# A change to a kernel

A Trainium2 kernel in raw Bass. Each change is traced through the code before it is run; then its result is given, and at the end why.

## The inputs

From the reference program:

~~~python
kernel_name = 'mk_decoder_postln_d1_seqx_r2_0a5fe8'
~~~

The reference program's inputs, by name, type and shape:

~~~text
x: float32 [16, 256, 512]
ctx_1024: float32 [16, 256, 512]
L0_attn_norm_w: float32 [512]
L0_attn_in_proj_w: float32 [2320, 512]
L0_attn_conv_w: float32 [1280, 4]
L0_attn_conv_b: float32 [1280]
L0_attn_dt_bias: float32 [16]
L0_attn_A_log: float32 [16]
L0_attn_D: float32 [16]
L0_attn_ssm_norm_w: float32 [1024]
L0_attn_out_proj_w: float32 [512, 1024]
L0_attn_post_norm_w: float32 [512]
L0_attn_gate_w: float32 [1376, 512]
L0_attn_up_w: float32 [1376, 512]
L0_attn_down_w: float32 [512, 1376]
L0_xattn_Wq: float32 [512, 512]
L0_xattn_bq: float32 [512]
L0_xattn_Wk: float32 [512, 512]
L0_xattn_bk: float32 [512]
L0_xattn_Wv: float32 [512, 512]
L0_xattn_bv: float32 [512]
L0_xattn_Wo: float32 [512, 512]
L0_xattn_bo: float32 [512]
L0_ffn_w1: float32 [2048, 512]
L0_ffn_b1: float32 [2048]
L0_ffn_w2: float32 [512, 2048]
L0_ffn_b2: float32 [512]
~~~

## The kernel

This version passes the check below. Parts that the changes do not touch are left out, as marked.

~~~python
import concourse.bass as bass
from concourse import mybir
from contextlib import ExitStack
F32 = mybir.dt.float32
F32R = mybir.dt.float32r
F16 = mybir.dt.float16
F8 = mybir.dt.float8e4
ALU = mybir.AluOpType
ACT = mybir.ActivationFunctionType
AX = mybir.AxisListType
P = 128
BATCH, SEQ, DM = 16, 256, 512
TOK = BATCH * SEQ
NT = 512
NP = TOK // NT
TT = NT // P
KD = DM // P
DI, NST, HD = 1024, 128, 64
NH = DI // HD
KI = DI // P
# ... lines 21 to 27 left out
AH, AD = 16, 32
# ... lines 29 to 31 left out
def at(eng, sem, value):
    if isinstance(value, int) and value <= 0:
        return
    eng.wait_ge(sem, value)
def wait_count(eng, sem, value, count, step):
    if isinstance(value, int):
        eng.wait_ge(sem, value)
    else:
        eng.wait_ge(sem, count)
        eng.reg_add(count, count, step)
def step_0(i):
    return isinstance(i, int) and i == 0
# ... lines 44 to 50 left out
def mm3(nc, out, l_hi, l_lo, r_hi, r_lo, first, last):
    nc.tensor.matmul(out, l_hi, r_hi, start=first, stop=False)
    nc.tensor.matmul(out, l_hi, r_lo, start=False, stop=False)
    return nc.tensor.matmul(out, l_lo, r_hi, start=False, stop=last)
class Counts:
# ... lines 56 to 62 stand in the diff
        self.smalls = self.his = self.los = self.dves = 0
        self.loads = [0] * self.SLOTS
    def stage(self, smalls, dves):
        self.smalls += 16 * smalls
        self.dves += dves
        return self.smalls, self.dves - dves
# ... lines 69 to 85 left out
class Shared:
    def __init__(self, nc, sem):
# ... lines 88 to 90 left out
        self.u_hi, self.u_lo = sb("u_hi", [P, KD, NT], F32R), sb("u_lo", [P, KD, NT], F32R)
# ... lines 92 to 99 left out
        self.s = {k: sem(f"sh_{k}") for k in "xf sq r0 r un T uhi ulo".split()}
# ... lines 101 to 103 left out
class Weights:
    def __init__(self, nc, su, slots, pieces, slot_of, pool_from=None):
        self.nc, self.su, self.pieces = nc, su, []
        self.load_next = self.act_next = self.dve_next = 0
        self.pool_next = pool_from
        last = {}
        for n, (src, hi, lo, scale) in enumerate(pieces):
            slot = slot_of(n)
            su.loads[slot] += 16
            p = dict(src=src, hi=hi, lo=lo, scale=scale, slot=slot, loaded=su.loads[slot], before=last.get(slot))
# ... lines 114 to 124 stand in the diff
            staged = slots[slot][0:hi.shape[0], 0:cols]
            if len(hi.shape) == 3:
                staged = staged.rearrange("p (k e) -> p k e", k=hi.shape[1])
            p["staged"] = staged
            self.pieces.append(p)
            last[slot] = n
    def lows(self, n=-1):
        return self.pieces[n]["lo_at"]
    def highs(self, n=-1):
        return self.pieces[n]["hi_at"]
    def load(self, sp, upto):
        for p in self.pieces[self.load_next:upto]:
            if p["before"] is not None:
                before = self.pieces[p["before"]]
                if before["lo"] is None:
                    sp.wait_ge(*before["hi_at"])
                else:
                    sp.wait_ge(*before["lo_at"])
            sp.dma_start(p["staged"], p["src"]).then_inc(self.su.load[p["slot"]], 16)
# ... lines 144 to 151 stand in the diff
        self.act_next = max(self.act_next, upto)
    def low(self, dve, upto):
        for p in self.pieces[self.dve_next:upto]:
            if p["lo"] is None or p["by_pool"]:
                continue
            dve.wait_ge(*p["hi_at"])
            hi = p["hi"].bitcast(F32)
            if p["scale"] is None:
                ins = self.nc.vector.tensor_tensor(p["lo"], p["staged"], hi, ALU.subtract)
            else:
                ins = self.nc.vector.scalar_tensor_tensor(p["lo"], p["staged"], p["scale"], hi, ALU.mult, ALU.subtract)
            ins.then_inc(self.su.lo, 1)
        self.dve_next = max(self.dve_next, upto)
# ... lines 165 to 174 stand in the diff
MX_COLS = (("eye0", NT), ("norm_w", KD), ("ssm_w", KI), ("conv_w", NCONV * DCONV), ("conv_b", NCONV),
           ("d_col", KI), ("dt_bias", TT * NH), ("a_log", TT * NH), ("sel_dt", NH))
GM_COLS = (("post_w", KD),)
AT_COLS = (("bq", HG), ("bk", HG), ("bv", DM), ("bo", DM), ("qscale", 1))
QM_COLS = (("b1", KF), ("b2", DM))
# ... lines 180 to 189 left out
def stage_mixer(nc, sem, su, sh, ps, x, h1, inp):
    me = Stage()
    CW = P // KD
    smalls, dve_0 = su.stage(smalls=4, dves=10)
# ... lines 194 to 199 left out
    wout_hi, wout_lo = sb("wout_hi", [P, KI, DM], F32R), sb("wout_lo", [P, KI, DM], F32R)
    sb.start(SEG[3])
    g_hi = [sb(f"g_hi{r}", [P, NT], F32R) for r in range(2)]
    g_lo = [sb(f"g_lo{r}", [P, NT], F32R) for r in range(2)]
# ... lines 204 to 208 left out
    zs = [sb(f"zs{r}", [P, NT]) for r in range(2)]
# ... lines 210 to 230 left out
    eye0, norm_w, ssm_w, conv_b, d_col, sel_dt = (part[n] for n in ("eye0", "norm_w", "ssm_w", "conv_b", "d_col", "sel_dt"))
# ... lines 232 to 234 left out
    xf, u_hi, u_lo, ident, eps, mhalf, junk, ms, rs0, rs = (
        sh.xf, sh.u_hi, sh.u_lo, sh.ident, sh.rms_eps, sh.mhalf, sh.junk, sh.ms, sh.rs0, sh.rs)
    Y, BC, MISC = ps[4], ps[5:7], ps[7]
    CB = [ps[5], ps[6]] + [ps[n % 4] for n in range(2, NCONV)]
# ... lines 239 to 241 left out
        return wx_hi, wx_lo, slice(o - DI, e - DI)
    wi = inp["in_wT"].rearrange("(k p) e -> k p e", p=P)
    wo = inp["out_wT"].rearrange("(k p) e -> k p e", p=P)
    pieces = []
# ... lines 246 to 260 stand in the diff
    me.s = s
    OUT = (2, 3, 0, 1)
    def ahead(i):
        return isinstance(i, int) and i == NP - 1
    CH = [8, 9] + list(range(KI))
    def turned(i, k):
        return ps[k] if step_0(i) else BC[k % 2]
    def x_bank(c):
        return ps[2 + c] if c < 2 else MISC
    def sync(sp):
        xs, hs = tokens(x), tokens(h1)
        def main(i):
# ... lines 273 to 278 left out
            if final(i):
                sp.wait_ge(s["sl"], NCONV * NP)
                sp.wait_ge(s["G"], NP)
                me.nxt.wt.load(sp, 4)
                sp.wait_ge(s["g"], KI * i + 4)
                me.nxt.wt.load(sp, 12)
# ... lines 285 to 288 left out
        sp.dma_start(cols[:, :], inp["mx_cols"]).then_inc(su.small, 16)
        sp.dma_start(ident[:, :], inp["ident"]).then_inc(su.small, 16)
        sp.dma_start(sel_f[:, :], inp["sel"]).then_inc(su.small, 16)
        sp.dma_start(sh.post_w[:, :], inp["gm_cols"]).then_inc(su.small, 16)
        wt.load(sp, len(pieces))
        steps(sp, main)
    def scalar(act):
        A = nc.scalar.activation
        d = {k: v[:, :, :] for k, v in dts.items()}
        def square(i, t):
# ... lines 299 to 303 left out
            A(junk[:, :], xf[:, t, :], ACT.Square, scale=DM ** -0.5, accum_out=ms[:, t:t + 1]).then_inc(s["sq"], 1)
        def norm(i, t):
            act.wait_ge(s["r"], i + 1)
            A(xf[:, t, :], xf[:, t, :], ACT.Copy, scale=rs[:, t:t + 1]).then_inc(s["un"], 1)
        def split(i, k):
# ... lines 309 to 315 stand in the diff
            for t in range(2):
                norm(i, t)
            act.wait_ge(su.small, smalls)
            act.wait_ge(su.dve, dve_0 + 7)
            A(a_neg[:, :, :], a_log, ACT.Exp).then_inc(su.act, 1)
            wt.high(act, KD)
            for k in range(KD):
                split(i, k)
            wt.high(act, 2 * KD)
        def tap(i, n):
# ... lines 326 to 328 left out
            A(cv[n % 2][:, :], CB[n][:, :], ACT.Identity, scale=conv_w[:, c, 3:4],
              bias=conv_b[:, c:c + 1]).then_inc(s["tap"], 1)
        def silu(i, n):
            c = CH[n]
            act.wait_ge(s["cv"], 3 * NCONV * i + 3 * (n + 1))
            if n == 0:
                at(act, s["G"], i)
# ... lines 336 to 340 left out
            A(dst, cv[n % 2][:, :], ACT.Silu).then_inc(s["sl"], 1)
        def zsilu(i, c):
            act.wait_ge(s["zp"], KI * i + c + 1)
            at(act, s["gs"], 2 * KI * i + 2 * c - 2)
            at(act, s["glo"], KI * i + c - 1)
            A(zs[c % 2][:, :], MISC[:, :], ACT.Silu).then_inc(s["z"], 1)
        def take_dt(i):
            act.wait_ge(s["dtp"], i + 1)
            A(cT[:, :], MISC[:, :], ACT.Copy).then_inc(s["dtc"], 1)
        def exp_ln(i):
            act.wait_ge(s["nab"], i + 1)
            A(d["ee"], d["nab"], ACT.Exp).then_inc(s["ee"], 1)
            act.wait_ge(s["u"], i + 1)
            A(d["ln"], d["u"], ACT.Ln).then_inc(s["ln"], 1)
        def scale_out(i, n):
# ... lines 356 to 359 left out
            A(m0[t][:, :], ps[t][:, :], ACT.Copy, scale=rg[:, t:t + 1]).then_inc(s["ho"], 1)
        def main(i):
            if step_0(i):
                take_dt(i)
                wt.high(act, 3 * KD)
# ... lines 365 to 372 left out
            A(d["da"], d["dta"], ACT.Exp).then_inc(s["da"], 1)
            silu(i, 0)
            for n in range(2, NCONV - 1):
                if n == NCONV - 4:
                    act.wait_ge(s["G"], i + 1)
                    at(act, s["M"], 2 * NH * i)
                    A(g0[:, :], MISC[:, :], ACT.Copy).then_inc(s["Ge"], 1)
                    A(g1[:, :], BC[1][:, 0:NT // 2], ACT.Copy).then_inc(s["Ge"], 1)
                if n == NCONV - 2:
                    zsilu(i, 0)
                    silu(i, n - 1)
                    tap(i, n)
                else:
# ... lines 386 to 392 stand in the diff
                    if j == 0:
                        silu(i, NCONV - 2)
                else:
                    for k in range(KD):
                        split(i + 1, k)
                if j in (5, 6):
                    norm(i + 1, 2 * j - 10)
# ... lines 400 to 406 stand in the diff
                else:
                    at(act, s["acc"], 7 * i + j - 1)
                A(acc[:, :] if j == 0 else sq[:, :], zs[j % 2][:, :], ACT.Square).then_inc(s["gs"], 1)
                if j == 1:
                    silu(i, NCONV - 1)
                if j < TT:
                    square(i + 1, j)
                if final(i) and j >= 1:
                    me.nxt.wt.high(act, j if j <= 4 else 4 + 2 * max(j - 5, 0))
# ... lines 416 to 422 left out
    def gpsimd(pool):
        G = nc.gpsimd.tensor_tensor
        def first(i):
            at(pool, s["un"], TT * i)
            pool.wait_ge(s["sq"], TT * i + TT)
            G(rs0[:, :], ms[:, :], eps[:, :], ALU.add).then_inc(s["r0"], 1)
            pool.wait_ge(s["r0"], i + 1)
            G(rs[:, :], rs0[:, :], mhalf[:, :], ALU.pow).then_inc(s["r"], 1)
        def add_squares(i, j):
            pool.wait_ge(s["gs"], 2 * KI * i + 2 * j + 2)
            at(pool, s["acc"], 7 * i + j - 1)
# ... lines 434 to 440 stand in the diff
                pool.wait_ge(s["sc"], NH * i + h + 1)
                G(m0[h % 4][:, :], m0[h % 4][:, :], g0[:, :], ALU.mult).then_inc(s["M"], 1)
                G(m1[h % 4][:, :], m1[h % 4][:, :], g1[:, :], ALU.mult).then_inc(s["M"], 1)
                if h % 2 == 1 and h >= 5:
# ... lines 445 to 450 left out
            G(rg[:, :], v0[:, :], mhalf[:, :], ALU.pow).then_inc(s["rg"], 1)
            if not final(i):
                pool.wait_ge(s["xr"], 16 * i + 16)
            for n, t in () if final(i) else enumerate(OUT):
                pool.wait_ge(s["ho"], TT * i + n + 1)
                G(xr[:, t, :], xr[:, t, :], m0[t][:, :], ALU.add).then_inc(s["h1"], 1)
        pool.wait_ge(su.dve, dve_0 + 4)
        first(0)
        steps(pool, main)
    def vector(dve):
# ... lines 461 to 467 stand in the diff
            V.memset(sh.ln_eps[:, :], LN_EPS).then_inc(su.dve, 1)
            V.memset(ones[:, :], 1.0).then_inc(su.dve, 1)
            V.memset(sel[:, :].bitcast(F32), 0.0).then_inc(su.dve, 1)
            V.memset(daT[:, :].bitcast(F32), 0.0).then_inc(su.dve, 1)
            dve.wait_ge(su.small, smalls)
# ... lines 473 to 476 left out
            for t in range(2, TT):
                V.tensor_scalar(xf[:, t, :], xf[:, t, :], rs[:, t:t + 1], None, ALU.mult).then_inc(s["un"], 1)
            wt.low(dve, KD)
# ... lines 480 to 485 left out
            V.tensor_scalar(a_neg[:, :, :], a_neg[:, :, :], -1.0, None, ALU.mult).then_inc(su.dve, 1)
            wt.low(dve, 3 * KD)
        d = {k: v[:, :, :] for k, v in dts.items()}
        def conv(i, n):
            c = CH[n]
            dve.wait_ge(s["tap"], NCONV * i + n + 1)
            src = CB[n][:, :].rearrange("p (b t) -> p b t", b=2)
            dst = cv[n % 2][:, :].rearrange("p (b t) -> p b t", b=2)
            for back in range(1, DCONV):
                if back > 1:
                    dve.wait_ge(s["cv"], 3 * NCONV * i + 3 * n + back - 1)
                V.scalar_tensor_tensor(dst[:, :, back:SEQ], src[:, :, 0:SEQ - back], conv_w[:, c, 3 - back:4 - back],
                                       dst[:, :, back:SEQ], ALU.mult, ALU.add).then_inc(s["cv"], 1)
        def scan(i, h):
# ... lines 500 to 504 left out
            V.tensor_tensor_scan(m0[h % 4][:, :], bank[:, :], eye0[:, :], 0.0, ALU.mult, ALU.add)
            V.tensor_tensor_scan(m1[h % 4][:, 0:P], bank[:, P:SEQ], ident[:, :], 0.0, ALU.mult, ALU.add)
            V.tensor_tensor_scan(m1[h % 4][:, P:2 * P], bank[:, SEQ + P:2 * SEQ], ident[:, :], 0.0, ALU.mult,
                                 ALU.add).then_inc(s["sc"], 1)
        def scale_x(i, c):
            at(dve, s["y"], KI * i + c - 1)
            dve.wait_ge(s["xt"], KI * i + c + 1)
            V.tensor_tensor(xdt[c % 2][:, :, :].rearrange("p t (h e) -> p t h e", e=HD),
                            x_bank(c)[:, :].rearrange("p (t h e) -> p t h e", t=TT, e=HD),
                            dts["dt"][:, :, 2 * c:2 * c + 2].unsqueeze(3).to_broadcast([P, TT, 2, HD]),
                            ALU.mult).then_inc(s["xd"], 1)
# ... lines 516 to 523 stand in the diff
                            ALU.add).then_inc(s["a"], 1)
            dve.wait_ge(s["a"], i + 1)
            V.scalar_tensor_tensor(d["nab"], d["a"], -1.0, d["a"], ALU.mult, ALU.min).then_inc(s["nab"], 1)
        def dt_second(i):
            dve.wait_ge(s["ee"], i + 1)
            V.tensor_scalar(d["u"], d["ee"], 1.0, None, ALU.add).then_inc(s["u"], 1)
            dve.wait_ge(s["u"], i + 1)
            V.scalar_tensor_tensor(d["c"], d["u"], -1.0, d["ee"], ALU.add, ALU.subtract).then_inc(s["c"], 1)
            V.reciprocal(d["rec"], d["u"]).then_inc(s["rec"], 1)
        def dt_third(i):
            dve.wait_ge(s["c"], i + 1)
            dve.wait_ge(s["rec"], i + 1)
            V.tensor_tensor(d["c2"], d["c"], d["rec"], ALU.mult).then_inc(s["c2"], 1)
            dve.wait_ge(s["c2"], i + 1)
            dve.wait_ge(s["ln"], i + 1)
            V.tensor_tensor(d["sp"], d["ln"], d["c2"], ALU.subtract).then_inc(s["sp"], 1)
# ... lines 540 to 544 left out
            V.tensor_tensor(d["dta"], d["dt"], a_neg[:, :, :], ALU.mult).then_inc(s["dta"], 1)
        def main(i):
# ... lines 547 to 556 left out
            V.tensor_copy(da_hl[:, :, 0:NH], d["da"]).then_inc(s["dah"], 1)
            dve.wait_ge(s["dah"], i + 1)
            V.tensor_tensor(da_hl[:, :, NH:2 * NH], d["da"], da_hl[:, :, 0:NH].bitcast(F32),
                            ALU.subtract).then_inc(s["dal"], 1)
            for n in range(2, 5):
# ... lines 562 to 567 stand in the diff
            dve.wait_ge(s["dac"], 3 * i + 1)
            for b in range(2):
                V.memset(daT[0:2 * NH, SEQ * b:SEQ * b + 1].bitcast(F32), 0.0).then_inc(s["dac"], 1)
            for n in range(5, NCONV - 1):
                if n == 6:
                    scan(i, 0)
                elif n == NCONV - 2:
                    scan(i, 1)
# ... lines 576 to 585 stand in the diff
                if 0 < j < KI - 1:
                    scan(i, 2 * j + 2)
                if j == KI - 1:
                    split(i + 1, 0)
                    split(i + 1, 1)
# ... lines 591 to 593 left out
                V.scalar_tensor_tensor(xc[:, j, :], xc[:, j, :], d_col[:, j:j + 1], Y[:, :], ALU.mult,
# ... lines 595 to 599 left out
                V.tensor_tensor(zs[j % 2][:, :], xc[:, j, :], zs[j % 2][:, :], ALU.mult).then_inc(s["g"], 1)
# ... lines 601 to 603 left out
                if final(i) and 2 <= j <= 5:
                    me.nxt.wt.low(dve, j - 1)
# ... lines 606 to 608 left out
            if final(i):
                me.nxt.wt.low(dve, 8)
# ... lines 611 to 613 left out
            V.tensor_scalar(v0[:, :], Y[:, 0:TT], 1.0 / DI, RMS_EPS, ALU.mult, ALU.add).then_inc(s["sse"], 1)
# ... lines 615 to 620 left out
            for t in range(TT) if final(i) else ():
                V.scalar_tensor_tensor(xr[:, t, :], ps[t][:, :], rg[:, t:t + 1], xr[:, t, :], ALU.mult,
# ... lines 623 to 625 left out
    def tensor(pe):
        T = nc.tensor
        def turn(i, k):
            if k == 0:
                if step_0(i):
                    pe.wait_ge(su.small, smalls)
                pe.wait_ge(s["un"], TT * i + TT)
                at(pe, s["sc"], NH * i)
            elif k >= 2 and not step_0(i):
                pe.wait_ge(s["ulo"], KD * i + k - 1)
            for t in range(TT):
                last = T.transpose(turned(i, k)[:, P * t:P * t + P], xf[:, t, P * k:P * k + P], ident[:, :])
# ... lines 638 to 641 left out
        def project(bank, e, also=None):
            w_hi, w_lo, cut = win(e, e + P)
            for k in range(KD):
                if also is not None and k == KD - 1:
                    pe.wait_ge(*also)
                last = mm3(nc, bank[:, :], w_hi[:, k, cut], w_lo[:, k, cut],
                           u_hi[:, k, :], u_lo[:, k, :], k == 0, k == KD - 1)
# ... lines 649 to 699 left out
        def chunk_out(i, j, also=None):
# ... lines 701 to 704 left out
            pe.wait_ge(s["glo"], KI * i + j + 1)
            for t in range(TT):
                if also is not None and t == TT - 1:
                    pe.wait_ge(*also)
                last = mm3(nc, ps[t][:, :], g_hi[j % 2][:, P * t:P * t + P], g_lo[j % 2][:, P * t:P * t + P],
                           wout_hi[:, j, :], wout_lo[:, j, :], j == 0, j == KI - 1)
            last.then_inc(s["out"], 1)
        def dt_in(i):
            if step_0(i):
                pe.wait_ge(*wt.lows(KD - 1))
            pe.wait_ge(s["ulo"], KD * i + KD)
# ... lines 716 to 718 left out
            for u in (u_hi, u_lo):
                for k in range(KD):
                    last = T.matmul(MISC[CW * k:CW * (k + 1), :], w_dt[:, k, :], u[:, k, :].bitcast(F32), start=u is u_hi,
                                    stop=u is u_lo)
# ... lines 723 to 727 left out
        def main(i):
# ... lines 729 to 737 left out
            pe.wait_ge(s["dal"], i + 1)
# ... lines 739 to 750 left out
            last.then_inc(s["G"], 1)
# ... lines 752 to 803 left out
def residual_norm(nc, dve, s, i, r, stats, mv, rstd, out):
    residual_statistics(nc, dve, s, i, r, stats, mv)
    dve.wait_ge(s["rstd"], i + 1)
    for t in range(TT):
        nc.vector.tensor_scalar(out[:, t, :], r[:, t, :], mv[:, t, 0:1], rstd[:, t:t + 1], ALU.subtract,
                                ALU.mult).then_inc(s["ln"], 1)
# ... lines 810 to 815 left out
def stage_gated_mlp(nc, sem, su, sh, ps, prev, x, h1, x1, inp):
    me = Stage()
    smalls, dve_0 = su.stage(smalls=0, dves=0)
# ... lines 819 to 852 left out
    hf, u_hi, u_lo, ident, post_w, rms_eps, ln_eps, mhalf, junk, ms, rs0, rs = (
        sh.xf, sh.u_hi, sh.u_lo, sh.ident, sh.post_w, sh.rms_eps, sh.ln_eps, sh.mhalf, sh.junk, sh.ms, sh.rs0, sh.rs)
# ... lines 855 to 858 left out
    pieces, gu_done, dn_done = [], [], []
    for blk, (d0, d1) in enumerate(((0, 3), (3, 7), (7, KM))):
        o, e = BLK[blk]
        for way, name in enumerate(("gate_wT", "up_wT")):
            for k in range(KD):
                pieces.append((inp[name][P * k:P * k + P, o:e], gu_hi[blk][:, k, way, :], gu_lo[blk][:, k, way, :],
                               post_w[:, k:k + 1]))
        gu_done.append(len(pieces) - 1)
        for c in range(d0, d1):
            dn_done.append(len(pieces))
            pieces.append((inp["down_wT"][P * c:P * c + rows(c), :], dn_hi[c][0:rows(c), :], dn_lo[c][0:rows(c), :], None))
    me.wt = wt = Weights(nc, su, [r[:, t, :] for t in range(TT)] + [xr[:, t, :] for t in range(TT)], pieces,
                         lambda n: n % (2 * TT))
    def split_by(j):
        return min(len(pieces), (9, 12)[j] if j < 2 else 5 + 7 * j)
    B = NP
    names = "hr xr st gt up dn sg m mh ml hx res bn mv var rstd ln".split()
    s = {**sh.s, **{k: sem(f"gm_{k}") for k in names}}
    me.s = s
    def turned(k):
        return TB[k % 2]
# ... lines 880 to 882 left out
    def norm(dve, i, t):
        dve.wait_ge(s["rstd"], i + 1)
        nc.vector.tensor_scalar(r[:, t, :], r[:, t, :], mv[:, t, 0:1], rstd[:, t:t + 1], ALU.subtract,
                                ALU.mult).then_inc(s["ln"], 1)
    me.store, me.norm = store, norm
    def sync(sp):
        xs, hs, os = tokens(x), tokens(h1), tokens(x1)
        def main(i):
# ... lines 891 to 896 left out
            if final(i):
                me.nxt.load_small(sp)
                sp.wait_ge(s["hx"], TT * NP)
                me.nxt.wt.load(sp, 4)
# ... lines 901 to 903 left out
                me.nxt.wt.load(sp, 8)
                sp.wait_ge(s["ml"], KM * NP)
                me.nxt.wt.load(sp, 16)
            else:
                store(sp, i)
        wt.load(sp, len(pieces))
# ... lines 910 to 912 left out
    def scalar(act):
        A = nc.scalar.activation
        def stats_norm(i):
            act.wait_ge(s["xf"], 16 * (i + B) + 16)
            for t in range(TT):
                act.wait_ge(s["sq"], TT * (i + B) + t)
                A(junk[:, :], hf[:, t, :], ACT.Square, scale=DM ** -0.5, accum_out=ms[:, t:t + 1]).then_inc(s["sq"], 1)
            act.wait_ge(s["r"], i + B + 1)
            for t in range(TT):
                A(hf[:, t, :], hf[:, t, :], ACT.Copy, scale=rs[:, t:t + 1]).then_inc(s["un"], 1)
        def split(i, k):
# ... lines 924 to 926 left out
            A(u_hi[:, k, :], turned(k)[:, :], ACT.Copy).then_inc(s["uhi"], 1)
        def silu(i, j):
# ... lines 929 to 931 left out
            A(sg[j % 2][0:n, :], GU[2 * j % 3][0:n, :], ACT.Silu).then_inc(s["sg"], 1)
        def high(i, j):
            n = rows(j)
            act.wait_ge(s["m"], KM * i + j + 1)
            at(act, s["dn"], KM * i + j - 1)
            A(m_hi[j % 2][0:n, :], m[j % 2][0:n, :], ACT.Copy).then_inc(s["mh"], 1)
        def main(i):
            if step_0(i):
                wt.high(act, split_by(0))
            silu(i, 0)
            for j in range(KM):
                if step_0(i):
# ... lines 944 to 947 left out
                    wt.high(act, split_by(j + 1))
# ... lines 949 to 953 left out
                high(i, j)
# ... lines 955 to 957 left out
                elif 5 <= j <= 8:
                    act.wait_ge(s["up"], KM * i + 4)
                    act.wait_ge(su.small, me.nxt.smalls)
                    me.nxt.wt.high(act, j - 4)
# ... lines 962 to 966 left out
            if final(i):
                me.nxt.context_high(act, 0, 2)
                me.nxt.context_high(act, 0, 3)
                me.nxt.wt.high(act, 8)
        steps(act, main)
    def gpsimd(pool):
        G = nc.gpsimd.tensor_tensor
        def first(i):
            pool.wait_ge(s["un"], TT * (i + B))
            pool.wait_ge(s["sq"], TT * (i + B) + TT)
            G(rs0[:, :], ms[:, :], rms_eps[:, :], ALU.add).then_inc(s["r0"], 1)
            pool.wait_ge(s["r0"], i + B + 1)
            G(rs[:, :], rs0[:, :], mhalf[:, :], ALU.pow).then_inc(s["r"], 1)
        def main(i):
            pool.wait_ge(s["xr"], 16 * i + 16)
            pool.wait_ge(s["hr"], 16 * i + 16)
            for t in range(TT):
                G(r[:, t, :], r[:, t, :], xr[:, t, :], ALU.add).then_inc(s["hx"], 1)
# ... lines 985 to 991 left out
    def vector(dve):
        V = nc.vector
        def split(i, k):
            dve.wait_ge(s["uhi"], KD * (i + B) + k + 1)
            V.tensor_tensor(u_lo[:, k, :], turned(k)[:, :], u_hi[:, k, :].bitcast(F32), ALU.subtract).then_inc(s["ulo"], 1)
        def product(i, j):
# ... lines 998 to 1002 left out
            V.tensor_tensor(m[j % 2][0:n, :], GU[(2 * j + 1) % 3][0:n, :], sg[j % 2][0:n, :], ALU.mult).then_inc(s["m"], 1)
        def low(i, j):
            n = rows(j)
            dve.wait_ge(s["mh"], KM * i + j + 1)
            V.tensor_tensor(m_lo[j % 2][0:n, :], m[j % 2][0:n, :], m_hi[j % 2][0:n, :].bitcast(F32),
                            ALU.subtract).then_inc(s["ml"], 1)
        def main(i):
            if step_0(i):
                wt.low(dve, split_by(0))
            for j in range(KM):
                product(i, j)
                if step_0(i):
                    if j == 2:
                        dve.wait_ge(prev.s["st"], 16 * NP)
                    wt.low(dve, split_by(j + 1))
# ... lines 1018 to 1020 left out
                low(i, j)
# ... lines 1022 to 1024 left out
                elif final(i) and 6 <= j <= 9:
                    me.nxt.wt.low(dve, j - 5)
            split(i + 1, 2)
            split(i + 1, 3)
            if final(i):
                me.nxt.wt.low(dve, 8)
# ... lines 1031 to 1039 left out
    def tensor(pe):
        T = nc.tensor
        def turn(i, k):
# ... lines 1043 to 1049 left out
            else:
                pe.wait_ge(s["ulo"], KD * (i + B) + k - 1)
            for t in range(TT):
                last_turn = T.transpose(turned(k)[:, P * t:P * t + P], hf[:, t, P * k:P * k + P], ident[:, :])
            last_turn.then_inc(s["T"], 1)
        def project(bank, way, j, n):
            hi, lo, cut = gu_hi[j // 4], gu_lo[j // 4], slice(P * (j % 4), P * (j % 4) + n)
            for k in range(KD):
                ins = mm3(nc, bank[0:n, :], hi[:, k, way, cut], lo[:, k, way, cut], u_hi[:, k, :], u_lo[:, k, :],
# ... lines 1059 to 1083 left out
        def main(i):
            pe.wait_ge(s["ulo"], KD * (i + B) + KD)
# ... lines 1086 to 1098 left out
def stage_attention(nc, sem, su, sh, ps, prev, x1, x2, inp):
    QS, SL = 8, 16
    me = Stage()
    smalls, dve_0 = su.stage(smalls=2, dves=4)
    me.smalls = smalls
# ... lines 1104 to 1116 left out
    weight_of("wo")
# ... lines 1118 to 1143 left out
    xf, u_hi, u_lo, ident, eps, mhalf = sh.xf, sh.u_hi, sh.u_lo, sh.ident, sh.ln_eps, sh.mhalf
    SC, PT, O, AB = ps[0:4], ps[4], ps[5], ps[6:8]
    B = 2 * NP
    pieces = []
    def weight(n, g):
        if n in ("wq", "wk"):
            e = slice(P * g, P * g + P)
            pieces.append((inp[f"{n}T"].rearrange("(k p) e -> p k e", p=P)[:, :, e], w[n][0][:, :, e], w[n][1][:, :, e],
                           qscale if n == "wq" else None))
        else:
            pieces.append((inp[f"{n}T"][P * g:P * g + P, :], w[n][0][:, g, :], w[n][1][:, g, :], None))
# ... lines 1155 to 1157 left out
    me.wt = wt = Weights(nc, su, [o[:, g, :] for g in range(HG)] + [t[:, :, :].rearrange("p t k -> p (t k)") for t in pr],
                         pieces, lambda n: n % 4 + 4 * (8 <= n < 12))
    names = ("cf xr st chi clo proj phi pout S nm e pt pte pv ou rinv rhi rlo rt rte rb on "
             "ohi olo hx res bn mv var rstd ln").split()
    s = {**sh.s, **{k: sem(f"at_{k}") for k in names}}
# ... lines 1163 to 1176 left out
    def before(i, slot, more=True):
# ... lines 1178 to 1193 left out
    def ahead(i, slot):
        return slot - NEXT if final(i) and slot >= NEXT else None
    def bank(i, slot):
        return EARLY[FIRST.index(slot) % 4] if isinstance(i, int) and i < 0 else AB[slot % 2]
    def turned(k):
        return AB[1 - k % 2]
    def load_small(sp):
        sp.dma_start(cols[:, :], inp["at_cols"]).then_inc(su.small, 16)
        sp.dma_start(sel_f[:, :], inp["sel4"]).then_inc(su.small, 16)
# ... lines 1203 to 1206 left out
    def context_high(act, i, k):
        act.wait_ge(s["cf"], 32 * i + 16 * (k // 2) + 16)
        at(act, s["proj"], 0 if step_0(i) else before(i - 1, FREE if isinstance(i, int) and i == 1 else 4) + 1)
        nc.scalar.activation(c_hi[:, k, :], cf[:, k % 2, :], ACT.Copy).then_inc(s["chi"], 1)
    def context_low(pool, i, k):
        pool.wait_ge(s["chi"], KD * i + k + 1)
        nc.gpsimd.tensor_tensor(c_lo[:, k, :], cf[:, k % 2, :], c_hi[:, k, :].bitcast(F32), ALU.subtract).then_inc(s["clo"], 1)
    def constants(dve):
        V = nc.vector
        V.memset(r_hl[:, :, :].bitcast(F32), 0.0).then_inc(su.dve, 1)
        V.memset(rT[:, :].bitcast(F32), 0.0).then_inc(su.dve, 1)
        dve.wait_ge(su.small, smalls)
        V.tensor_copy(sel[:, :, :].rearrange("p h m -> p (h m)"), sel_f[:, :]).then_inc(su.dve, 1)
        V.tensor_scalar(bq, bq, qscale, None, ALU.mult).then_inc(su.dve, 1)
# ... lines 1221 to 1253 left out
    def scalar(act):
        A = nc.scalar.activation
        def split_u(i, k):
            act.wait_ge(s["T"], KD * (i + B) + k + 1)
            A(u_hi[:, k, :], turned(k)[:, :], ACT.Copy).then_inc(s["uhi"], 1)
        def round_qk(i, slot):
# ... lines 1260 to 1264 left out
            A(dst[:, g, :], bank(i, slot)[:, :], ACT.Identity, bias=bias[:, g:g + 1]).then_inc(s["phi"], 1)
# ... lines 1266 to 1274 left out
        def take_rT(i, g):
            act.wait_ge(s["rt"], HG * i + g + 1)
            at(act, s["rb"], HG * i + g)
            A(rT[0:2 * AH, :], AB[1][0:2 * AH, :], ACT.Copy).then_inc(s["rte"], 1)
        def heads_out(i, g):
# ... lines 1280 to 1283 left out
            A(o[:, g, :], O[:, :], ACT.Copy).then_inc(s["ou"], 1)
        def round_out(i, g):
# ... lines 1286 to 1289 left out
            A(o_hi[:, g, :], o[:, g, :], ACT.Copy).then_inc(s["ohi"], 1)
        def main(i):
            more = not final(i)
            for n in range(QS):
# ... lines 1294 to 1325 left out
                if not more and n >= 3:
                    act.wait_ge(s["proj"], before(i, 4) + 1)
                    act.wait_ge(su.small, me.nxt.smalls)
                    me.nxt.wt.high(act, 2 * (n - 2))
        act.wait_ge(su.dve, dve_0 + 4)
        for n, slot in enumerate(FIRST):
# ... lines 1332 to 1338 left out
    def gpsimd(pool):
        G = nc.gpsimd.tensor_tensor
        def normed(i):
# ... lines 1342 to 1344 left out
            for t in range(TT):
                nc.gpsimd.tensor_scalar(r[:, t, :], r[:, t, :], mv[:, t, 0:1], rstd[:, t:t + 1], ALU.subtract,
                                        ALU.mult).then_inc(s["ln"], 1)
        def out_low(i, g):
            pool.wait_ge(s["ohi"], HG * i + g + 1)
            G(o_lo[:, g, :], o[:, g, :], o_hi[:, g, :].bitcast(F32), ALU.subtract).then_inc(s["olo"], 1)
        def main(i):
# ... lines 1352 to 1365 left out
            for t in range(TT):
                G(r[:, t, :], r[:, t, :], bo[:, :], ALU.add).then_inc(s["hx"], 1)
        pool.wait_ge(su.small, smalls)
# ... lines 1369 to 1371 left out
    def vector(dve):
        V = nc.vector
        def split_u(i, k):
            dve.wait_ge(s["uhi"], KD * (i + B) + k + 1)
            V.tensor_tensor(u_lo[:, k, :], turned(k)[:, :], u_hi[:, k, :].bitcast(F32), ALU.subtract).then_inc(s["ulo"], 1)
        def take(i, slot):
# ... lines 1378 to 1384 left out
            else:
                lo, hi, bias = (q_lo, q_hi, bq) if name == "q" else (k_lo, k_hi, bk)
                dve.wait_ge(s["phi"], rounded(i, slot) + 1)
                V.scalar_tensor_tensor(lo[:, g, :], bank(i, slot)[:, :], bias[:, g:g + 1], hi[:, g, :].bitcast(F32), ALU.add,
                                       ALU.subtract).then_inc(s["pout"], 1)
        def residual(i, t, src):
            dve.wait_ge(s["hx"], TT * i + t + 1)
            V.tensor_tensor(r[:, t, :], src[:, :], r[:, t, :], ALU.add).then_inc(s["pout"], 1)
# ... lines 1393 to 1408 left out
        def invert(i, g):
            hi = slice(4 * g, 4 * g + 4)
            dve.wait_ge(s["e"], 8 * QS * i + 16 * (g + 1))
            V.reciprocal(rinv[:, :, hi], sums[:, :, hi]).then_inc(s["rinv"], 1)
        def halves(i, g):
            hi, lo = slice(4 * g, 4 * g + 4), slice(AH + 4 * g, AH + 4 * g + 4)
            dve.wait_ge(s["rinv"], HG * i + g + 1)
            V.tensor_copy(r_hl[:, :, hi], rinv[:, :, hi]).then_inc(s["rhi"], 1)
            dve.wait_ge(s["rhi"], HG * i + g + 1)
            V.tensor_tensor(r_hl[:, :, lo], rinv[:, :, hi], r_hl[:, :, hi].bitcast(F32), ALU.subtract).then_inc(s["rlo"], 1)
        def normalise(i, g):
            dve.wait_ge(s["rb"], HG * i + g + 1)
            dve.wait_ge(s["ou"], HG * i + g + 1)
            V.tensor_tensor(o[:, g, :], AB[0][:, :], o[:, g, :], ALU.mult).then_inc(s["on"], 1)
# ... lines 1423 to 1469 left out
        for n, slot in enumerate(FIRST):
# ... lines 1471 to 1483 left out
    def tensor(pe):
# ... lines 1485 to 1491 left out
        def project(i, slot, half):
# ... lines 1493 to 1506 left out
            if name == "q" and g == 0:
                pe.wait_ge(s["ulo"], KD * (i + 1 + B) + 2 * half + 2)
# ... lines 1509 to 1511 left out
            hi, lo = {"q": (u_hi, u_lo), "k": (c_hi, c_lo), "v": (c_hi, c_lo), "o": (o_hi, o_lo)}[name]
# ... lines 1513 to 1564 left out
        def main(i):
            more = not final(i)
            for n in range(QS):
# ... lines 1568 to 1574 left out
                if has(i, 2 * n, more):
                    if n == 1 and not step_0(i):
                        pe.wait_ge(s["on"], HG * i)
                    elif n in (2, 4):
                        pe.wait_ge(s["ulo"], KD * (i + 1 + B) + n)
# ... lines 1580 to 1589 left out
                elif n % 2 == 0 and n > 0:
                    if ahead(i, 2 * n):
                        pe.wait_ge(me.nxt.s["h8"], ahead(i, 2 * n))
# ... lines 1593 to 1605 left out
                if has(i, 2 * n + 1, more):
                    if n == 0 and not step_0(i):
                        pe.wait_ge(s["rte"], HG * i)
                    elif n in TURN:
                        pe.wait_ge(s["ulo"], KD * (i + 1 + B) + n)
# ... lines 1611 to 1618 left out
                if ahead(i, 2 * n) and n % 2 == 0:
                    pe.wait_ge(me.nxt.s["h8"], ahead(i, 2 * n) + 1)
# ... lines 1621 to 1639 left out
        for slot in FIRST:
# ... lines 1641 to 1668 left out
def stage_quantised_mlp(nc, sem, su, sh, ps, prev, x2, out, inp):
    me = Stage()
    smalls, dve_0 = su.stage(smalls=1, dves=2)
# ... lines 1672 to 1698 left out
    xf, u_hi, u_lo, ident, eps, mhalf = sh.xf, sh.u_hi, sh.u_lo, sh.ident, sh.ln_eps, sh.mhalf
    pieces = [(inp["w1T"].rearrange("(k p) e -> p k e", p=P)[:, :, P * c:P * c + P], w1_hi[c][:, :, :],
               w1_lo[c][:, :, :], None) for c in range(KF)]
    pieces += [(inp["w2T"][P * c:P * c + P, :], w2q[:, c, :], None, None) for c in range(KF)]
    me.wt = wt = Weights(nc, su, [t[:, :] for t in slots], pieces, lambda n: n % 8)
# ... lines 1704 to 1707 left out
    s = {**sh.s, **{k: sem(f"qm_{k}") for k in names}}
    me.s, me.smalls = s, smalls
    def load_small(sp):
        sp.dma_start(cols[:, :], inp["qm_cols"]).then_inc(su.small, 16)
# ... lines 1712 to 1714 left out
    def constants(dve):
        dve.wait_ge(su.small, smalls)
# ... lines 1717 to 1719 left out
    def chunk(pe, i, c, bank, half=None):
        if half != 1:
            if step_0(i):
                pe.wait_ge(*wt.lows(c))
            if c == 0:
                pe.wait_ge(s["ulo"], KD * (i + B) + KD)
# ... lines 1726 to 1753 left out
    def scalar(act):
        A = nc.scalar.activation
        h_count = act.alloc_register("qm_h_count")
        act.reg_mov(h_count, KF + 1)
        def split(i, k):
# ... lines 1759 to 1761 left out
            A(u_hi[:, k, :], MISC[:, :], ACT.Copy).then_inc(s["uhi"], 1)
        def main(i):
            at(act, s["y"], TT * i)
            for c in range(EARLY if step_0(i) else 0, KF):
# ... lines 1766 to 1769 left out
                A(h8[:, c, :], HB[c % 3][:, :], ACT.Relu, bias=b1[:, c:c + 1], saturate=False).then_inc(s["h8"], 1)
# ... lines 1771 to 1775 left out
        act.wait_ge(su.small, smalls)
        steps(act, main)
    def gpsimd(pool):
        G = nc.gpsimd.tensor_tensor
        def main(i):
# ... lines 1781 to 1783 left out
            for t in range(TT):
                n = i + t + 1
                pool.wait_ge(s["mv"], TT * i + t + 1)
                G(var[:, t:t + 1], mv[:, t, 1:2], eps[:, t:t + 1], ALU.add).then_inc(s["var"], 1)
                pool.wait_ge(s["var"], n)
                G(rstd[:, t:t + 1], var[:, t:t + 1], mhalf[:, t:t + 1], ALU.pow).then_inc(s["rstd"], 1)
        steps(pool, main)
    def vector(dve):
        V = nc.vector
        def split(i, k):
            dve.wait_ge(s["uhi"], KD * (i + B) + k + 1)
            V.tensor_tensor(u_lo[:, k, :], MISC[:, :], u_hi[:, k, :].bitcast(F32), ALU.subtract).then_inc(s["ulo"], 1)
# ... lines 1796 to 1800 left out
        def norm(i, t):
            dve.wait_ge(s["rstd"], i + t + 1)
            V.tensor_scalar(r[:, t, :], r[:, t, :], mv[:, t, 0:1], rstd[:, t:t + 1], ALU.subtract,
                            ALU.mult).then_inc(s["ln"], 1)
# ... lines 1805 to 1825 left out
    def tensor(pe):
# ... lines 1827 to 1830 left out
        def turn(i, k):
            if k == 0:
                pe.wait_ge(s["xf"], 16 * (i + B) + 16)
            else:
                pe.wait_ge(s["ulo"], KD * (i + B) + k)
# ... lines 1836 to 1870 left out
def build(nc, inp, out):
    with ExitStack() as ctx:
        def sem(name):
            return ctx.enter_context(nc.semaphore(name))
        su, sh = Counts(sem), Shared(nc, sem)
# ... lines 1876 to 1879 left out
        mx = stage_mixer(nc, sem, su, sh, ps, inp["x"], h1, inp)
        gm = stage_gated_mlp(nc, sem, su, sh, ps, mx, inp["x"], h1, x1, inp)
        at = stage_attention(nc, sem, su, sh, ps, gm, x1, x2, inp)
        qm = stage_quantised_mlp(nc, sem, su, sh, ps, at, x2, out, inp)
# ... lines 1884 to 1906 left out
def kernel(**inputs):
# ... lines 1908 to 1916 left out
    small = {
# ... lines 1918 to 1951 left out
~~~

## The check

Each version is built for the chip and then run in the instruction-level simulator with its race detector on. The run must end, and the outputs must be finite and agree with the reference within bounds. A version can fail by a data race, a semaphore race, a deadlock, NaN or inf, wrong values, a read of memory that it has not written, or a refusal by the build. The simulator fills memory that was never written with NaN and refuses most reads of bytes that still belong to an earlier tile. The race detector takes semaphore waits and drains, with what follows from them, as order. Queue order serves between TensorE's matmuls and transposes, except in the row-tile case below; on another engine it does not order a compute instruction's write after an earlier compute instruction's read, whatever the distance. It also counts as data races, when nothing orders them, two engines on one PSUM bank and 32-partition quadrant, reads included; two matmuls from different row tiles of one tiling mode into one bank and quadrant; and two Pool instructions in which different Q7 cores both read or both write the same 16 partitions, the cores being counted from each operand's start partition. A wait on an engine's compute instruction covers its earlier compute instructions. Most reads of SBUF or PSUM bytes last written under another tensor's name are refused, padding included.

## Change 1, to the kernel above

~~~diff
--- before.py
+++ after.py
@@ -56,7 +56,7 @@
     SLOTS = 24
     def __init__(self, sem):
         self.small, self.hi, self.lo = sem("set_small"), sem("set_hi"), sem("set_lo")
-        self.pool_scaled, self.pool_hi, self.pool_lo = sem("set_pool_scaled"), sem("set_pool_hi"), sem("set_pool_lo")
+        self.pool_lo = sem("set_pool_lo")
         self.pool_pieces = 0
         self.load = [sem(f"set_load{r}") for r in range(self.SLOTS)]
         self.act, self.dve = sem("set_act"), sem("set_dve")
@@ -114,11 +114,12 @@
             p["by_pool"] = pool_from is not None and n >= pool_from
             if p["by_pool"]:
                 su.pool_pieces += 1
-                p["scaled"], p["hi_at"], p["lo_at"] = su.pool_pieces, (su.pool_hi, su.pool_pieces), (su.pool_lo, su.pool_pieces)
+                p["lo_at"] = su.pool_lo, su.pool_pieces
             else:
-                su.his += 1
                 su.los += lo is not None
-                p["hi_at"], p["lo_at"] = (su.hi, su.his), (su.lo, su.los)
+                p["lo_at"] = su.lo, su.los
+            su.his += 1
+            p["hi_at"] = su.hi, su.his
             cols = 1
             for d in hi.shape[1:]:
                 cols *= d
@@ -144,8 +145,6 @@
         self.load_next = max(self.load_next, upto)
     def high(self, act, upto):
         for p in self.pieces[self.act_next:upto]:
-            if p["by_pool"]:
-                continue
             act.wait_ge(self.su.load[p["slot"]], p["loaded"])
             kind = {"saturate": False} if p["lo"] is None else {} if p["scale"] is None else {"scale": p["scale"]}
             self.nc.scalar.activation(p["hi"], p["staged"], ACT.Copy, **kind).then_inc(self.su.hi, 1)
@@ -165,10 +164,6 @@
     def by_pool(self, pool, upto):
         G = self.nc.gpsimd
         for p in self.pieces[self.pool_next:upto]:
-            pool.wait_ge(self.su.load[p["slot"]], p["loaded"])
-            G.tensor_scalar(p["staged"], p["staged"], p["scale"], None, ALU.mult).then_inc(self.su.pool_scaled, 1)
-            pool.wait_ge(self.su.pool_scaled, p["scaled"])
-            G.tensor_copy(p["hi"], p["staged"]).then_inc(self.su.pool_hi, 1)
             pool.wait_ge(*p["hi_at"])
             G.tensor_tensor(p["lo"], p["staged"], p["hi"].bitcast(F32), ALU.subtract).then_inc(self.su.pool_lo, 1)
         self.pool_next = max(self.pool_next, upto)
@@ -246,15 +241,15 @@
     for o, e in ((E_B, DIP), (E_X, E_X + 512), (E_X + 512, E_B), (E_Z, 512), (512, E_X)):
         hi, lo, at_e = win(o, e)
         for k in range(KD):
-            pieces.append((wi[k][:, o:e], hi[:, k, at_e], lo[:, k, at_e], norm_w[:, k:k + 1]))
+            pieces.append((wi[k][:, o:e], hi[:, k, at_e], lo[:, k, at_e], None))
     IN_PIECES = len(pieces)
     for k in range(KI):
-        pieces.append((wo[k], wout_hi[:, k, :], wout_lo[:, k, :], ssm_w[:, k:k + 1]))
+        pieces.append((wo[k], wout_hi[:, k, :], wout_lo[:, k, :], None))
     sb.start(SEG[6])
     places = [xc[:, c, :] for c in range(KI)] + [sb(f"stage{n}", [P, NT])[:, :] for n in range(KI)]
     sb.start(SEG[3])
     places += [sb(f"stage{KI + n}", [P, NT])[:, :] for n in range(KD)] + [xr[:, t, :] for t in range(TT)]
-    wt = Weights(nc, su, places, pieces, lambda n: n if n < IN_PIECES else IN_PIECES + n % TT, IN_PIECES)
+    wt = Weights(nc, su, places, pieces, lambda n: n if n < IN_PIECES else IN_PIECES + n % TT, IN_PIECES - KD)
     names = ("x0 xr st dtp dtc dtt in G dat bc zp xt y out ss a nab ee u ln c rec c2 sp dt dta da dah dal "
              "dac tap cv sl Ge z xd sc M t g gs glo acc sse rg ho h1").split()
     s = {**sh.s, **{k: sem(f"mx_{k}") for k in names}}
@@ -309,7 +304,8 @@
             if k == 0:
                 at(act, s["zp"], KI * i)
             act.wait_ge(s["T"], KD * i + k + 1)
-            A(u_hi[:, k, :], turned(i, k)[:, :], ACT.Copy).then_inc(s["uhi"], 1)
+            kind = {} if ahead(i - 1) else {"scale": norm_w[:, k:k + 1]}
+            A(u_hi[:, k, :], turned(i, k)[:, :], ACT.Copy, **kind).then_inc(s["uhi"], 1)
         def first(i):
             for t in range(TT):
                 square(i, t)
@@ -386,7 +382,7 @@
                     tap(i, n)
                     silu(i, n - 1)
                 if step_0(i):
-                    wt.high(act, min(3 * KD + 2 * (n - 1), IN_PIECES))
+                    wt.high(act, 3 * KD + 2 * (n - 1))
             for j in range(KI):
                 if j + 1 < KI:
                     zsilu(i, j + 1)
@@ -400,7 +396,7 @@
                     norm(i + 1, 2 * j - 9)
                 act.wait_ge(s["g"], KI * i + j + 1)
                 at(act, s["out"], KI * i + j - 1)
-                A(g_hi[j % 2][:, :], zs[j % 2][:, :], ACT.Copy).then_inc(s["gs"], 1)
+                A(g_hi[j % 2][:, :], zs[j % 2][:, :], ACT.Copy, scale=ssm_w[:, j:j + 1]).then_inc(s["gs"], 1)
                 if j == 0:
                     tap(i, NCONV - 1)
                     at(act, s["ss"], i)
@@ -434,7 +430,7 @@
             G(acc[:, :], acc[:, :], sq[:, :], ALU.add).then_inc(s["acc"], 1)
         def main(i):
             if step_0(i):
-                pool.wait_ge(su.small, smalls)
+                pool.wait_ge(s["dal"], 1)
                 wt.by_pool(pool, len(pieces))
             pool.wait_ge(s["Ge"], 2 * i + 2)
             for h in range(NH):
@@ -461,7 +457,11 @@
         V = nc.vector
         def split(i, k):
             dve.wait_ge(s["uhi"], KD * i + k + 1)
-            V.tensor_tensor(u_lo[:, k, :], turned(i, k)[:, :], u_hi[:, k, :].bitcast(F32), ALU.subtract).then_inc(s["ulo"], 1)
+            src, hi = turned(i, k)[:, :], u_hi[:, k, :].bitcast(F32)
+            if ahead(i - 1):
+                V.tensor_tensor(u_lo[:, k, :], src, hi, ALU.subtract).then_inc(s["ulo"], 1)
+            else:
+                V.scalar_tensor_tensor(u_lo[:, k, :], src, norm_w[:, k:k + 1], hi, ALU.mult, ALU.subtract).then_inc(s["ulo"], 1)
         def first(i):
             V.memset(eps[:, :], RMS_EPS).then_inc(su.dve, 1)
             V.memset(mhalf[:, :], -0.5).then_inc(su.dve, 1)
@@ -516,8 +516,8 @@
         def g_low(i, j):
             dve.wait_ge(s["gs"], 2 * KI * i + 2 * j + 1)
             at(dve, s["out"], KI * i + j - 1)
-            V.tensor_tensor(g_lo[j % 2][:, :], zs[j % 2][:, :], g_hi[j % 2][:, :].bitcast(F32),
-                            ALU.subtract).then_inc(s["glo"], 1)
+            V.scalar_tensor_tensor(g_lo[j % 2][:, :], zs[j % 2][:, :], ssm_w[:, j:j + 1], g_hi[j % 2][:, :].bitcast(F32),
+                                   ALU.mult, ALU.subtract).then_inc(s["glo"], 1)
         def dt_first(i):
             dve.wait_ge(s["dtt"], i + 1)
             V.tensor_tensor(d["a"], MISC[:, 0:TT * NH].rearrange("p (t h) -> p t h", h=NH), dt_bias[:, :, :],
@@ -562,6 +562,8 @@
                 conv(i, n)
                 if step_0(i):
                     wt.low(dve, 3 * KD + n - 1)
+            if step_0(i):
+                wt.low(dve, 4 * KD)
             dve.wait_ge(s["dat"], i + 1)
             at(dve, s["bc"], NH * i)
             V.tensor_copy(daT[0:2 * NH, :], Y[0:2 * NH, :]).then_inc(s["dac"], 1)
@@ -576,10 +578,6 @@
                     scan(i, 2)
                     scale_x(i, 0)
                 conv(i, n)
-                if step_0(i):
-                    wt.low(dve, 3 * KD + n - 1)
-            if step_0(i):
-                wt.low(dve, IN_PIECES)
             for j in range(KI):
                 if j >= 2:
                     g_low(i, j - 1)
~~~

### Trace

1. The diff, in order.
 - `Counts`: semaphores `pool_scaled` and `pool_hi` go; `pool_lo` stays.
 - `Weights.__init__`: every piece now takes `hi_at` from `su.hi`; Pool pieces keep `lo_at` on `pool_lo`.
 - `high`: the skip of Pool pieces goes, so ACT rounds every piece it is asked for.
 - `by_pool`: the load wait, scaling and copy go; the wait on `hi_at` and the subtract stay.
 - Pieces: the `norm_w` and `ssm_w` scales become `None`; the Pool starts at `IN_PIECES - KD`.
 - ACT `split` and DVE `split`: scale by `norm_w` unless `ahead(i - 1)`.
 - ACT main: the `min(..., IN_PIECES)` bound on `wt.high` goes.
 - `g_hi`, `g_lo`: scaled by `ssm_w`.
 - Pool main: waits `s["dal"]` ≥ 1 in place of `su.small`.
 - DVE main: `wt.low(dve, 4 * KD)` after n = 4; the later lows go.

2. Constants. KD = 512/128 = 4 and KI = 1024/128 = 8. Five groups of four give `IN_PIECES` = 20, and the `wout` pieces bring the list to 28. The Pool takes pieces 16 to 27. `CH = [8, 9] + list(range(KI))` has ten entries, and `tap` and `silu` index it up to `NCONV - 1`, with x chunks 0 to 7 all convolved, so `NCONV` = 10.

3. Slots: pieces 0 to 19 have their own; pieces 20 to 27 use `IN_PIECES + n % TT`, that is slots 20 to 23 twice. Piece 24 has `before` = 20. `load` waits for that piece's `lo_at`, now (`pool_lo`, 5), since pieces 16 to 19 take counts 1 to 4. The Pool's subtract is the last reader of the staged bytes and follows the ACT read through `hi_at`, so the reload is ordered after both readers. That place closes.

4. Scale operands. `norm_w[:, k:k + 1]` and `ssm_w[:, j:j + 1]` are `[P, 1]` columns of `cols`. ACT `first` waits `su.small` before its splits and DVE `first` waits it too. The Trainium skill says that ScalarE takes a per-partition scale pointer and VectorE a pointer scalar at its own dtype; `scalar_tensor_tensor` here has one PSUM and one SBUF tensor input. These are legal.

5. Values. Is any weight still scaled twice or not at all? `in_wT` pieces lose `norm_w` and `u_hi`/`u_lo` gain it on the same contraction rows k. `out_wT` pieces lose `ssm_w` and `g_hi`/`g_lo` gain it on rows j. The squares still read `zs`, unscaled, as before. `ahead(i - 1)` is true at i = NP, the split made for the gated MLP, whose pieces carry `post_w` themselves. The products agree.

6. DVE lows. In the n = 2, 3, 4 trips lows reach 13, 14, 15, then 16. ACT highs reach 14, 16, 18 in the same trips, so `su.hi` ≥ 16 is met at ACT's n = 3. Pieces 16 to 19 fall to the Pool, and `low` skips them through `p["by_pool"]`. This closes.

7. The Pool's start. It waits `s["dal"]` ≥ 1, which DVE posts after `da` from ACT. `da` precedes ACT's n loop. No circle there. The Pool then runs `wt.by_pool(pool, len(pieces))` to the end, over pieces 16 to 27, before the first `pool.wait_ge(s["Ge"], ...)` and before any `M`. Its last two waits are `su.hi` ≥ 27 and ≥ 28.

8. Who supplies those 28 increments? Only `high` on ACT now. Calls in the mixer: `KD`, `2 * KD`, `3 * KD`, and in the loop `for n in range(2, NCONV - 1)` the line `wt.high(act, 3 * KD + 2 * (n - 1))`. By hand:
 - n = 2: 14.
 - n = 3: 16.
 - n = 5: 20.
 - n = 6: 22.
 - n = 7: 24.
 - n = 8, the last: 12 + 14 = 26.
 The slice is `pieces[act_next:upto]`, so pieces 26 and 27 are not rounded. `su.hi` stands at 26.

9. Can n = 8 itself complete? It rounds pieces 24 and 25, whose loads need the Pool's lows of 20 and 21. Those need `su.hi` ≥ 21 and 22, given at n = 6. It completes.

10. Might a left-out line round pieces 26 and 27? The loop body is fully visible, lines 375 to 389 joined with the hunk, and so is the j loop through line 415. Left-out lines 365 to 372 stand before `da`. A call there covering pieces 26 and 27 would need reloads released by Pool lows, which need `dal`, which needs `da`: a circle too. Lines 416 to 422 follow line 415, and any call placed there inside `main` comes after ACT's first `act.wait_ge(s["g"], KI * i + j + 1)` with j = 0.

11. Can that wait be met without the Pool? `g` for j = 0 comes from `V.tensor_tensor(zs...)` after `xc[:, 0]` is combined with `Y`, the product of the heads. The heads' masks are `m0` and `m1`, multiplied by the Pool with `.then_inc(s["M"], 1)`, all after `by_pool`. The PE wait on `M` is in left-out lines, but DVE must also reuse `m0[h % 4]`, and ACT's own later lines lean on `M`. The data flow from scan through Pool to matmul leaves no way to `Y` without the Pool.

12. Might the next stage's highs lift `su.hi` to 27? `me.nxt.wt.high` runs only under `final(i) and j >= 1`, past the j = 0 wait of the first pass. ACT cannot reach it. So the Pool stands at `su.hi` ≥ 27, ACT at `g` ≥ 1, and PE, DVE and SP stop behind them.

13. Weighing. Slot reuse, scaling and operands close. The missing two highs are met in the first pass on every schedule, before any output is written. The forecast is a hang with the Pool waiting for an ACT increment that sits behind the Pool's own work.

Verdict before the run: it deadlocks (chance of passing: 4 in 100).

### Result

The version deadlocked.

~~~text
DeadlockException: Deadlock detected!
simulate(): machine quiescent with 42 timeline(s) still parked — deadlock:
  core 0 I-2825: parked on SemWait { wait: SyncWait { sync_type: semaphore, id: 101, ant_name: Some("set_hi"), wait_mode: sem_ge_imm, wait_value: Some(27), wait_reg: None }, receive_overhead_ns: 35 }
  core 0 I-300: parked on SemWait { wait: SyncWait { sync_type: semaphore, id: 103, ant_name: Some("set_pool_lo"), wait_mode: sem_ge_imm, wait_value: Some(12), wait_reg: None }, receive_overhead_ns: 0 }
  core 0 I-3555: parked on SemWait { wait: SyncWait { sync_type: semaphore, id: 150, ant_name: Some("mx_y"), wait_mode: sem_ge_imm, wait_value: Some(1), wait_reg: None }, receive_overhead_ns: 7 }
  core 0 I-6289: parked on SemWait { wait: SyncWait { sync_type: semaphore, id: 175, ant_name: Some("mx_M"), wait_mode: sem_ge_imm, wait_value: Some(4), wait_reg: None }, receive_overhead_ns: 29 }
[cut]
~~~

## Trying a fix

Steps 7, 8 and 11 found it: I-2825, parked on `set_hi` ≥ 27, fits the Pool's wait for piece 26, while `wt.high` stops at 26. `mx_M`, `mx_y` and `set_pool_lo` ≥ 12 wait behind it. ACT needs the two highs before its first `g` wait.

~~~diff
--- before.py
+++ after.py
@@ -384,4 +384,6 @@
                 if step_0(i):
                     wt.high(act, 3 * KD + 2 * (n - 1))
+            if step_0(i):
+                wt.high(act, len(pieces))
             for j in range(KI):
                 if j + 1 < KI:
~~~

ACT now rounds pieces 26 and 27 before the j loop, so `su.hi` reaches 28. Their reloads need `pool_lo` 7 and 8, which need `su.hi` 23 and 24, already given at n = 7, so no new circle arises. The Pool then reaches its head products. The remaining risk is a race on staging bytes reused by later tiles, or a left-out wait that the hang hid; the printed chains through `M` and `g` make that unlikely. Chance of passing: 88 in 100.

The patched version passed the check.

The run confirms that the patched version ends with correct values and without a race; it was not run on a chip. The patch cures the fault: ACT itself supplies the two missing increments, and every part of the change stays. It gives up nothing that the printed lines show. The same could be mended inside the n loop, by letting the trip n = `NCONV - 2` reach `len(pieces)`.

## Why change 1 failed

The rule is that a wait for a count can be met only if the increments come from work that does not itself wait behind the waiter. `pool.wait_ge(*p["hi_at"])` now takes its counts from `Weights.high` on ACT.

In the passing kernel ACT could stop at `IN_PIECES` = 20 harmlessly, because `by_pool` waited on the loads and raised `pool_hi` itself.

A chip would hang too (not run): the Trainium skill's page on debugging hangs names unsatisfiable semaphore waits as a cause.

The trace in hindsight. The forecast was right, by the right cause. Step 8 decided it, with 26 against 28.

Step 4, "here has one PSUM and one SBUF tensor input", is false for `g_low`: `zs` and `g_hi` are both SBUF; it is true of `split`. Step 6, "`low` skips them through `p["by_pool"]`", is not what the printed lines show: the mixer's printed calls of `wt.low` end at `4 * KD` = 16 and never come to pieces 16 to 19; its conclusion stands. Step 11, "ACT's own later lines lean on `M`", is not shown for the first pass (lines 356 to 359, ahead of `scale_out`'s write of `m0`, are left out): ACT's one printed wait on `M` is `at(act, s["M"], 2 * NH * i)`, value 0, and it stands before the j loop.

Step 11 rested on left-out PE lines; the `mx_M` and `mx_y` entries support it. Step 12's ACT "at `g` ≥ 1" is not among the printed entries of the message; `zsilu(i, 1)` comes first and could park. Step 10's doubt about left-out highs is settled by `set_hi` stuck below 27, and the patched version, which adds only those two highs, passed.

To carry over. When a change moves increments from one engine to another, add up the new supplier's calls over its real loop range and compare the last total with the largest waited count that must be met before that supplier can go on.
